# A change to a kernel

A Trainium2 kernel in raw Bass. Each change is traced through the code before it is run; then its result is given, and at the end why.

## The inputs

From the reference program:

~~~python
kernel_name = 'mk_xattn_ffn_d1_seqx_r8_f8f17d'
~~~

The reference program's inputs, by name, type and shape:

~~~text
x: float32 [2, 256, 256]
ctx_512: float32 [2, 512, 64]
L0_xattn_Wq: float32 [2048, 256]
L0_xattn_w_kc_q: float32 [16, 128, 192]
L0_xattn_w_kc_kv: float32 [16, 128, 64]
L0_xattn_W_qr: float32 [16, 192, 64]
L0_xattn_W_kr: float32 [16, 64, 64]
L0_xattn_Wo: float32 [256, 2048]
L0_ffn_gate_weight: float32 [32, 256]
L0_ffn_e_score_correction_bias: float32 [32]
L0_ffn_w1: float32 [32, 128, 256]
L0_ffn_w3: float32 [32, 128, 256]
L0_ffn_w2: float32 [32, 256, 128]
L0_ffn_ws1: float32 [128, 256]
L0_ffn_ws3: float32 [128, 256]
L0_ffn_ws2: float32 [256, 128]
~~~

## The kernel

This version passes the check below. Parts that the changes do not touch are left out, as marked.

~~~python
from contextlib import ExitStack
import numpy as np
import concourse.bass as bass
from concourse import mybir
ALU = mybir.AluOpType
ACT = mybir.ActivationFunctionType
AX = mybir.AxisListType
F32 = mybir.dt.float32
F32R = mybir.dt.float32r
U32 = mybir.dt.uint32
P = 128
B, S, D = 2, 256, 256
L, DC = 512, 64
H, K, R, CQ = 16, 128, 64, 192
T = B * S
TT = T // P
ND = D // P
LC = L // P
HALF = CQ // 2
E, G, GE, TOPG, TOPK, I = 32, 4, 8, 2, 4, 128
SCALE = 2.5
EPS = 1e-5
HG = 4
NG = H // HG
NPG = HG // 2
NP = H // 2
NQT = 3
TAIL = 2 * HALF - P
REST = HALF - TAIL
WM = HG * (D + CQ)
WG = NPG * NQT * P + NPG * P
WN = HG * (DC + D)
WGRP = WM + WG + WN
TILES = H * B * (S // P)
TPG = TILES // NG
WE = 2 * ND * I + D
NX = E + 1
BLK = 64
NU = E
DIR = 12
NG_U = NU - DIR
XG, XS, YS, GS = 4, 4, 4, 4
NK = TT * TOPK
C_LT, C_ONE, C_IOTA, C_PAD, C_VAL, C_TS, C_TI, C_END = 0, P, P + E, P + E + BLK, P + 2 * E + BLK, P + 2 * E + BLK + NK, \
    P + 3 * E + BLK + NK, P + 4 * E + BLK + NK
C_OV, C_END = C_END, C_END + E
SPL_M = 3
GRPS = TILES // 4
QR, PR = 3, 4
LOOK, ALAG, CLAG = 2, 5, 7
PACE = 3
BY_V = (1, 3)
def build(nc, x, ctx_kv, w_attn, w_gate, gate_bias, w_exp, rope_q, rope_kv, ident_in, iota_in, w_sh, moe_c, iota_t, xn_dram, y_dram, out):
    with ExitStack() as stack:
        def sb(name, shape, dt=F32):
            return stack.enter_context(nc.sbuf_tensor(name, shape, dt))
        def sem(name):
            return stack.enter_context(nc.semaphore(name))
        x_sb = sb("x_sb", [P, TT, D])
        xn = sb("xn", [P, TT, D])
        xnT = sb("xnT", [P, 2, ND, T], F32R)
        nmat = sb("nmat", [P, NP, D])
        rope = sb("rope", [P, NQT, 2, S])
        rtmp = sb("rtmp", [P, 4, T])
        kdup = sb("kdup", [P, 2, B * L], F32R)
        prob = sb("prob", [P, 3, L])
        pT = sb("pT", [P, PR, LC, S])
        ctmp = sb("ctmp", [P, 2, S])
        ctT = sb("ctT", [P, NP, T])
# ... lines 70 to 104 left out
        found = sb("found", [P, E])
        idx = sb("idx", [P, 2, NU], U32)
        eo = sb("eo", [P, E], U32)
        place = sb("place", [P, 2, NK], U32)
        placef = sb("placef", [P, 3, NK])
        wsum = sb("wsum", [P, TT, 3])
        wslot = sb("wslot", [P, DIR])
        tokf = sb("tokf", [P, DIR])
        shift = sb("shift", [P, TT, 1])
        stage = sb("stage", [P, NU])
        epsc = sb("epsc", [P, 1])
        warm = sb("warm", [P, 2])
        early = ExitStack()
        def sb_early(name, shape, dt=F32):
            return early.enter_context(nc.sbuf_tensor(name, shape, dt))
# ... lines 120 to 127 left out
        bank = [stack.enter_context(nc.psum_tensor(f"bank{i}", [P, 512], F32)) for i in range(8)]
# ... lines 129 to 144 left out
        cnt_ps = bank[7][0:E, 0:E]
        inv_ps = bank[7][0:BLK, 0:2 * NU]
        xt_ps = bank[3]
        hu_ps = bank[0:2]
        gt_ps = bank[6]
        acc_ps = (bank[4], bank[7])
        sw_ps = bank[7][0:BLK, D:D + 2 * DIR]
        yu_ps = (bank[2], bank[5])
        def half_of(g):
            return (g % 2) * WGRP
        def wq(g, i, dc):
            a = half_of(g) + i * (D + CQ) + dc * P
            return wring[:, a:a + P]
        def wkcq(g, i):
            a = half_of(g) + i * (D + CQ) + D
            return wring[:, a:a + CQ]
        def wqrT(g, j, k):
            a = half_of(g) + WM + (j * NQT + k) * P
            return wring[:, a:a + P]
        def wkrT(g, j):
            a = half_of(g) + WM + NPG * NQT * P + j * P
            return wring[:, a:a + P]
        def wkv(g, i):
            a = half_of(g) + WM + WG + i * DC
            return wring[:, a:a + DC]
        def woT(g, i):
            a = half_of(g) + WM + WG + HG * DC + i * D
            return wring[:, a:a + D]
        m_v = msplit[:, 0:2 * ND * NPG * NQT * P].rearrange("p (s d j k n) -> p s d j k n", s=2, d=ND, j=NPG, k=NQT)
        moe = kvtab[:, :, :, :].rearrange("p n a c -> p (n a c)")
        rt_flat = rtmp[:, :, :].rearrange("p a t -> p (a t)")
        w_shared = rt_flat[:, 0:WE]
        xT_f = kvr[:, :, :, :].rearrange("p n a c -> p (n a c)").rearrange("p (d t) -> p d t", d=ND)
        xraw_T = pT[:, :, :, :].rearrange("p r c s -> p (r c s)")[:, 0:ND * T].rearrange("p (d t) -> p d t", d=ND)
        lgT = masked[:, :, :].rearrange("p t e -> p (t e)")
        eq_v = prob[:, 0, :]
        sh_s, sh_g = prob[:, 1, :], prob[:, 2, :]
        ct_flat = ctT[:, :, :].rearrange("p n t -> p (n t)")
        ones = xnT[:, :, :, :].rearrange("p a d t -> p (a d t)")
        one_ov, one_st = ones[:, 0:T], ones[:, T:2 * T]
        one_both = ones[:, 0:2 * T].rearrange("p (s i e) -> p s i e", s=2, e=E)
        one_r = ones[:, 2 * T:4 * T].rearrange("p (i r) -> p i r", r=BLK)
        sel_a, sel_b, em_a = ct_flat[:, 4 * T:5 * T], ct_flat[:, 5 * T:6 * T], ct_flat[:, 6 * T:6 * T + T // 2]
        xg = rope[:, :, :, :].rearrange("p k a s -> p (k a) s")
        xTu = nmat[:, 0:XS, :].rearrange("p r (d q) -> p r d q", d=ND)
        yu = nmat[:, XS:XS + YS, :]
        kv_flat = kv[:, :, :].rearrange("p n c -> p (n c)")
        su = kv_flat[:, 0:2 * I].rearrange("p (r n) -> p r n", r=2)
        gu = kv_flat[:, 2 * I:4 * I].rearrange("p (r n) -> p r n", r=2)
        gTu = ctmp[:, :, :].rearrange("p a s -> p (a s)")[:, 0:GS * P].rearrange("p (r n) -> p r n", r=GS)
        one_hot = kdup[:, :, :].rearrange("p a t -> p (a t)").rearrange("p (r i t) -> p r i t", r=2, i=2)
        yd = xnT[:, :, :, :].rearrange("p a d t -> p (a d t)").rearrange("p (r i a d) -> p r i a d", r=2, i=2, a=2)
        tokens = rt_flat[:, 2 * T:3 * T]
        w_both = ct_flat[:, 6 * T:6 * T + 2 * NK * DIR].rearrange("p (s i e) -> p s i e", s=2, e=DIR)
        w_ov, w_st = w_both[:, 0, :, :], w_both[:, 1, :, :]
        y4 = ctT[:, :, :].rearrange("p n t -> p (n t)").rearrange("p (t k d) -> p t k d", t=TT, k=TOPK)
        iota_over = moe[:, C_OV:C_END]
        lower, ones_e, iota_b = moe[:, C_LT:C_ONE], moe[:, C_ONE:C_IOTA], moe[:, C_IOTA:C_PAD]
        pad_row, val_row = moe[:, C_PAD:C_VAL], moe[:, C_VAL:C_TS]
        tri_s, tri_i = moe[0:E, C_TS:C_TI], moe[0:E, C_TI:C_OV]
        probs = [prob[:, 0, :], prob[:, 1, :], prob[:, 2, :], xn[:, 0:2, :].rearrange("p t d -> p (t d)")]
        wide = xn[:, 2:4, :].rearrange("p t (s m) -> p t s m", s=2)
        def f(ap):
            return ap.bitcast(F32)
        d_x = sem("d_x"); d_kv = sem("d_kv"); d_const = sem("d_const"); d_rope = sem("d_rope"); d_gate = sem("d_gate")
        d_wm = [[sem(f"d_wm{i}_{j}") for j in range(HG)] for i in range(2)]
        d_wg = [sem(f"d_wg{i}") for i in range(2)]
        d_wn = [sem(f"d_wn{i}") for i in range(2)]
        d_ws = sem("d_ws")
        d_sh = sem("d_sh"); d_moe = sem("d_moe"); d_xn = [sem(f"d_xn{i}") for i in range(TT)]
        d_xg = [sem(f"d_xg{i}") for i in range(XG)]; d_yu = [sem(f"d_yu{i}") for i in range(YS // 2)]
        d_y4 = [sem(f"d_y4{i}") for i in range(TT * TOPK)]
        d_out = sem("d_out")
# ... lines 218 to 220 left out
        kv_roped = sem("kv_roped")
        xT_mm = sem("xT_mm"); xT_hi = sem("xT_hi"); xT_lo = sem("xT_lo")
        kT_mm = sem("kT_mm"); kT_hi = sem("kT_hi"); kT_lo = sem("kT_lo")
        wk_full = sem("wk_full"); wk_out = sem("wk_out"); m_lo = sem("m_lo")
        rope_a = sem("rope_a"); rope_p = sem("rope_p")
        q_lo = sem("q_lo")
        s_mm = sem("s_mm"); s_max = sem("s_max"); s_exp = sem("s_exp"); s_inv = sem("s_inv")
        t_mm = sem("t_mm"); t_out = sem("t_out"); t_outv = sem("t_outv")
        r_mm = sem("r_mm"); s_wide = sem("s_wide"); pv_mm = sem("pv_mm"); c_half = sem("c_half"); c_sum = sem("c_sum")
        o_mm = sem("o_mm"); x1_done = sem("x1_done"); x1_stat = sem("x1_stat"); x2_std = sem("x2_std"); x2_mv = sem("x2_mv"); x2_n = sem("x2_n")
        y_mm = sem("y_mm"); y_fa = sem("y_fa"); n_mm = sem("n_mm"); n_ev = sem("n_ev"); rs_done = sem("rs_done"); lg_n = sem("lg_n")
        gs_mm = sem("gs_mm"); gate_c = sem("gate_c")
        lgT_mm = sem("lgT_mm"); lgT_ev = sem("lgT_ev"); lg_mm = sem("lg_mm"); lg_sc = sem("lg_sc")
        sh1_mm = sem("sh1_mm"); sh3_mm = sem("sh3_mm"); sh_silu = sem("sh_silu"); sh_gated = sem("sh_gated")
        sh_mm = sem("sh_mm"); sh_sum = sem("sh_sum")
        em_done = sem("em_done"); cnt_mm = sem("cnt_mm"); rank_mm = sem("rank_mm"); ov_done = sem("ov_done")
        base_mm = sem("base_mm"); cmp_done = sem("cmp_done"); eo_mm = sem("eo_mm"); eo_done = sem("eo_done")
        st_done = sem("st_done"); ov_one = sem("ov_one"); r_done = sem("r_done")
        inv_mm = sem("inv_mm"); idx_done = sem("idx_done")
        placed = sem("placed")
        xt_mm = sem("xt_mm"); xt_ev = sem("xt_ev"); hu_mm = sem("hu_mm"); su_done = sem("su_done"); gu_done = sem("gu_done")
        gt_mm = sem("gt_mm"); gt_ev = sem("gt_ev"); yu_mm = sem("yu_mm"); yu_ev = sem("yu_ev")
        fill_in = sem("fill_in"); q_own = sem("q_own"); q_swap = sem("q_swap")
        d_iota = sem("d_iota"); w_one = sem("w_one"); sw_mm = sem("sw_mm"); sw_done = sem("sw_done")
        oh_done = sem("oh_done"); yd_hi = sem("yd_hi"); acc_mm = sem("acc_mm")
        fin = sem("fin")
        PLAN = [
            {2: "M0", 3: "M1", 4: "-P0 -P1 -P2 A0", 5: "-N0 -N1", 6: "B0", 7: "C0 G0", 8: "M2 M3", 9: "A1 G1", 10: "B1 R0 R1 R2", 11: "C1", 13: "N0", 15: "P0 P1 P2"},
            {0: "-N1", 3: "M0 M1", 6: "A0 B0 M2", 7: "G0 M3 C0", 9: "z0 A1 B1", 10: "R0 R1 R2", 11: "C1", 12: "G1", 14: "P0 P1", 15: "P2 N0"},
            {1: "-N1", 2: "M0", 3: "M1", 6: "A0 B0", 7: "M2 C0", 8: "G0 M3", 10: "A1 B1", 11: "R0 R1 R2 C1", 13: "N0", 14: "G1", 15: "N1"},
            {0: "-P0 -P1 -P2", 2: "O0 O1 O2 O3", 8: "O4", 11: "S0", 15: "O5 O6"},
        ]
        def steps(t):
            g = t // TPG
            for s in PLAN[g].get(t % TPG, "").split():
                yield (g, s[1], int(s[2])) if s[0] == "-" else (g + 1, s[0], int(s[1]))
        PROLOGUE = [(0, s[0], int(s[1])) for s in "W6 M0 W2 X0 M1 W3 A0 B0 x0 G0 C0 M2 W5 z0 M3 R0 K0 R1 R2 A1 B1 C1 G1".split()]
        SEQ = PROLOGUE + [s for t in range(TILES) for s in steps(t)]
        USED = [s for s in SEQ if s[1] in "MGABCN" or (s[1] in "RP" and s[2] == NQT - 1)]
        USE = {s: u for u, s in enumerate(USED)}
        BY_DVE = [(NPG * g + i, "xyz".index(kind)) for g, kind, i in SEQ if kind in "xyz"]
        BY_POOL = [(p, k) for p in range(NP) for k in range(NQT) if (p, k) not in BY_DVE]
        TURNED = [s for s in USED if s[1] in "ABC"]
        def use(g, kind, i):
            return USE[g, kind, i]
        N_DONE = [max(use(g, kind, i) for kind, i in (("N", 1), ("M", HG - 1), ("G", 1))) + 1 for g in range(NG)]
        Q_DONE = [[max(use(g, kind, j) for kind in "ABC") + 1 for j in range(NPG)] for g in range(NG)]
        def await_out(eng, t):
            n, r = divmod(t, 4)
            k = len([i for i in range(r + 1) if i in BY_V])
            if r + 1 > k or n:
                eng.wait_ge(t_out, (4 - len(BY_V)) * n + r + 1 - k)
            if k or (n and BY_V):
                eng.wait_ge(t_outv, len(BY_V) * n + k)
        def m_parts(u, i):
            src = work[u % 2][:, 0:ND * CQ].rearrange("p (d a n) -> p d a n", d=ND, a=2)
            j = i // 2
            hd = i % 2
            own = [m_v[:, s, :, j, hd, :].rearrange("p d (a n) -> p d a n", a=2) for s in range(2)]
            rest = [m_v[:, s, :, j, 2, :].rearrange("p d (a i n) -> p d a i n", a=2, i=2)[:, :, :, hd, :] for s in range(2)]
            return [(own[0], own[1], src[:, :, :, 0:TAIL]), (rest[0], rest[1], src[:, :, :, TAIL:HALF])]
        block = stack.enter_context(nc.Block())
        def rope_tile(eng, link, g, j, k, scratch):
            if g >= 1:
                eng.wait_ge(wk_full, use(g - 1, "RP"[j], 2) + 1)
            own, other = abuf[:, j, k, :], abuf[:, j, NQT + k, :]
            cos = rope[:, k, 0, :].unsqueeze(1).to_broadcast([P, B, S])
            sin = rope[:, k, 1, :].unsqueeze(1).to_broadcast([P, B, S])
            t0, t1 = rtmp[:, scratch, :], rtmp[:, scratch + 1, :]
            eng.tensor_tensor(t0.rearrange("p (b s) -> p b s", b=B), own.rearrange("p (b s) -> p b s", b=B), cos, ALU.mult)
            link(eng.tensor_tensor(t1.rearrange("p (b s) -> p b s", b=B), other.rearrange("p (b s) -> p b s", b=B), sin,
                                   ALU.mult))
            return eng.tensor_tensor(roped[:, j, k, :], t0, t1, ALU.add)
        def await_roped(eng, p, k):
            if (p, k) in BY_DVE:
                eng.wait_ge(rope_a, BY_DVE.index((p, k)) + 1)
            else:
                eng.wait_ge(rope_p, BY_POOL.index((p, k)) + 1)
        def await_ropes(eng):
            eng.wait_ge(rope_p, len(BY_POOL))
            if BY_DVE:
                eng.wait_ge(rope_a, len(BY_DVE))
        @block.sync
        def _(sp):
            sp.dma_start(x_sb[:, :, :], x).then_inc(d_x, 16)
            def load_group(g, part):
                if part[0] == "m":
                    a, n, s = int(part[1]) * (D + CQ), D + CQ, d_wm[g % 2][int(part[1])]
                else:
                    a, n, s = {"g": (WM, WG, d_wg[g % 2]), "n": (WM + WG, WN, d_wn[g % 2])}[part]
                sp.dma_start(wring[:, half_of(g) + a:half_of(g) + a + n], w_attn[g, :, a:a + n]).then_inc(s, 16)
# ... lines 312 to 316 left out
            sp.dma_start(kvtab[:, :, :, :], rope_kv).then_inc(d_kv, 16)
            sp.dma_start(rope[:, :, :, :], rope_q).then_inc(d_rope, 16)
            load_group(0, "g")
            load_group(0, "n")
# ... lines 321 to 331 left out
            def load_expert(e):
                sp.dma_start(wall[:, e * WE:(e + 1) * WE], w_exp[e]).then_inc(d_ws, 16)
            held = 0
            for n, end in enumerate((WGRP, 2 * WGRP, 2 * WGRP + SPL_M * 2 * WE, 2 * WGRP + SPL_M * 2 * WE + 4 * NQT * T)):
                if n == 0:
                    sp.wait_ge(wk_full, N_DONE[NG - 2])
                elif n == 1:
                    sp.wait_ge(wk_full, N_DONE[NG - 1])
                elif n == 2:
                    sp.wait_ge(wk_full, max(*Q_DONE[NG - 1], N_DONE[NG - 1]))
                else:
# ... lines 343 to 359 left out
            for j in range(NG_U // 2):
                sp.wait_ge(yu_ev, j + 1)
                r = 2 * j % YS
                sp.dma_start(y_dram[2 * j * P:(2 * j + 2) * P, :].rearrange("(r p) d -> p r d", r=2), yu[:, r:r + 2, :]) \
                  .then_inc(d_yu[j % (YS // 2)], 16)
            for tt in range(TT):
                sp.wait_ge(fin, tt + 1)
# ... lines 367 to 369 left out
        def _(pe):
            def split3(out_ap, a_hi, a_lo, b_hi, b_lo, first, last):
                pe.matmul(out_ap, a_hi, b_hi, start=first, stop=False)
                pe.matmul(out_ap, a_hi, b_lo, start=False, stop=False)
                return pe.matmul(out_ap, a_lo, b_hi, start=False, stop=last)
            def fill(n):
                for _ in range(n):
                    pe.matmul(pv_ps[:, 0:S], prob[:, 0, 0:P], prob[:, 0, 0:S], start=True, stop=True)
            def bank_free(u):
                if u >= 2:
                    g, kind, i = USED[u - 2]
                    if kind == "M":
                        pe.wait_ge(m_lo, HG * g + i + 1)
                    elif kind in "RP":
                        pe.wait_ge(q_lo, NPG * g + "RP".index(kind) + 1)
                    else:
                        pe.wait_ge(wk_out, u - 1)
                        if kind in "ABC":
                            pe.wait_ge(q_swap, TURNED.index((g, kind, i)) + 1)
            def step(g, kind, i):
# ... lines 390 to 418 left out
                elif kind in "RP":
# ... lines 420 to 428 left out
                    else:
                        pe.matmul(work[u % 2][:, :], gmat[:, j, i, :], roped[:, j, i, :],
                                  start=False, stop=True, skip_group_check=True).then_inc(wk_full, 1)
                elif kind == "W":
                    fill(i)
# ... lines 434 to 446 left out
                elif kind == "O":
                    pe.wait_ge(wk_out, len(USED))
                    pe.wait_ge(q_lo, NP)
                    pe.wait_ge(c_sum, 2 * i + 2)
# ... lines 451 to 456 left out
                elif kind == "S":
                    for tt in range(TT):
                        pe.matmul(o_ps[tt // 2][:, (tt % 2) * D:(tt % 2 + 1) * D], ident[:, :], x_sb[:, tt, :],
                                  start=False, stop=False, skip_group_check=True)
            def scores(t):
                n, hh, st = t // 4, (t // 2) % 2, t % 2
                p, b = divmod(n, 2)
                pe.wait_ge(q_lo, p + 1)
                if t == 0:
                    pe.wait_ge(kT_lo, 2)
                if t >= 3:
                    pe.wait_ge(s_exp, t - 2)
                q = qsp[:, p % QR, hh, b * S + st * P:b * S + (st + 1) * P]
                pe.matmul(s_ps[t % 3][:, :], q, kdup[:, 0, b * L:(b + 1) * L], start=True, stop=False)
                pe.matmul(s_ps[t % 3][:, :], q, kdup[:, 1, b * L:(b + 1) * L], start=False, stop=True) \
                  .then_inc(s_mm, 1)
            def transposes(t):
                pe.wait_ge(s_exp, t + 1)
                if t >= 2:
                    await_out(pe, t - 2)
                for lc in range(LC):
                    mm = pe.transpose(t_ps[t % 2][:, lc * P:(lc + 1) * P], probs[t % 4][:, lc * P:(lc + 1) * P],
                                      ident[:, :])
                mm.then_inc(t_mm, 1)
            def quotients(n):
                pe.wait_ge(s_wide, n + 1)
                for st in range(2):
                    mm = pe.transpose(pv_ps[:, S + st * P:S + (st + 1) * P], wide[:, n % 2, st, :], ident[:, :])
                mm.then_inc(r_mm, 1)
            def attend(n):
                b = n % 2
                await_out(pe, 4 * n + 3)
                if n >= 1:
                    pe.wait_ge(c_sum, n)
                for lc in range(LC):
                    for hh in range(2):
                        mm = pe.matmul(pv_ps[hh * DC:(hh + 1) * DC, 0:S], kvr[:, b * LC + lc, 0, :],
                                       pT[:, (2 * n + hh) % PR, lc, :], start=(lc == 0), stop=(lc == LC - 1))
                        if lc == LC - 1:
                            mm.then_inc(pv_mm, 1)
# ... lines 497 to 502 left out
            for t in range(TILES):
# ... lines 504 to 506 left out
                n, late = divmod(t - ALAG, 4)
                if late == 0 and n >= 0:
                    attend(n)
                if late == 1 and n >= 0:
                    quotients(n)
                for s in steps(t):
# ... lines 513 to 526 left out
            def rows_T(k, bank_of, rows, signal):
                for tt in range(2 * k, 2 * k + 2):
                    for dc in range(ND):
                        mm = pe.transpose(bank_of[k][:, (dc * 2 + tt % 2) * P:(dc * 2 + tt % 2 + 1) * P],
                                          rows[:, tt, dc * P:(dc + 1) * P], ident[:, :])
                mm.then_inc(signal, 1)
            def keep_busy(n):
                for _ in range(n):
                    pe.matmul(bank[0][:, :], kdup[:, 0, 0:P], kdup[:, 0, 0:L], start=True, stop=True)
            def logits_T(k):
                for dc in range(ND):
                    for tt in range(2 * k, 2 * k + 2):
                        mm = pe.matmul(lgT_ps[tt * E:(tt + 1) * E, :], gateT[:, dc, :], xraw_T[:, dc, tt * P:(tt + 1) * P],
                                       start=(dc == 0), stop=(dc == ND - 1))
                mm.then_inc(lgT_mm, 1)
            def slot_weights():
                pe.wait_ge(w_one, 2)
                for k in range(NK):
                    mm = pe.matmul(sw_ps, f(one_r[:, k, :]), w_both[:, :, k, :], start=(k == 0), stop=(k == NK - 1))
                mm.then_inc(sw_mm, 1)
            def combine(p):
                pe.wait_ge(yu_ev, NG_U // 2 + p + 1)
                pe.wait_ge(oh_done, p + 1)
                for i in range(2):
                    for hl in range(2):
                        for tt in range(TT):
                            mm = pe.matmul(acc_ps[tt // 2][:, (tt % 2) * D:(tt % 2 + 1) * D],
                                           one_hot[:, p % 2, i, tt * P:(tt + 1) * P], yd[:, p % 2, i, hl, :],
                                           start=(p == 0 and i == 0 and hl == 0 and tt % 2 == 0),
                                           stop=(p == DIR // 2 - 1 and i == 1 and hl == 1 and tt % 2 == 1), skip_group_check=True)
                mm.then_inc(acc_mm, 1)
            def x_rows(j):
                if j >= 1:
                    pe.wait_ge(xt_ev, j)
                for u in (2 * j, 2 * j + 1):
                    pe.wait_ge(d_xg[u % XG], 16 * (u // XG + 1))
                    for dc in range(ND):
                        mm = pe.transpose(xt_ps[:, (u % 2 * ND + dc) * P:(u % 2 * ND + dc + 1) * P],
                                          xg[:, u % XG, dc * P:(dc + 1) * P], ident[:, :])
                mm.then_inc(xt_mm, 1)
            def hidden(j):
                pe.wait_ge(xt_ev, j + 1)
                if j >= 2:
                    pe.wait_ge(gu_done, j - 1)
                for u in (2 * j, 2 * j + 1):
                    for dc in range(ND):
                        for s, w in enumerate((over_w[u], u * WE)):
                            mm = pe.matmul(hu_ps[j % 2][s * BLK:(s + 1) * BLK, (u % 2) * 2 * I:(u % 2 + 1) * 2 * I],
                                           xTu[:, u % XS, dc, s * BLK:(s + 1) * BLK],
                                           wall[:, bass.ds(w + dc * 2 * I, 2 * I)], start=(dc == 0), stop=(dc == ND - 1))
                mm.then_inc(hu_mm, 1)
            def g_rows(j):
                pe.wait_ge(gu_done, j + 1)
                if j >= 1:
                    pe.wait_ge(gt_ev, j)
                for i in range(2):
                    mm = pe.transpose(gt_ps[:, i * P:(i + 1) * P], gu[:, i, :], ident[:, :])
                mm.then_inc(gt_mm, 1)
            def out_rows(j):
                pe.wait_ge(gt_ev, j + 1)
                if j == 0:
                    pe.wait_ge(sh_sum, TT)
                if j >= 2:
                    pe.wait_ge(yu_ev, j - 1)
                for u in (2 * j, 2 * j + 1):
                    for s, w in enumerate((over_w[u], u * WE)):
                        mm = pe.matmul(yu_ps[j % 2][s * BLK:(s + 1) * BLK, (u % 2) * D:(u % 2 + 1) * D],
                                       gTu[:, u % GS, s * BLK:(s + 1) * BLK],
                                       wall[:, bass.ds(w + 2 * ND * I, D)], start=True, stop=True)
                mm.then_inc(yu_mm, 1)
            def shared_hidden(w, signal):
                for dc in range(ND):
                    a = dc * 2 * I + w * I
                    mm = pe.matmul(sh_ps[w][:, :], w_shared[:, a:a + I], xT_f[:, dc, :], start=(dc == 0), stop=(dc == ND - 1))
                mm.then_inc(signal, 1)
            def shared_out(k):
                for tt in range(2 * k, 2 * k + 2):
                    mm = pe.matmul(sy_ps[k][:, (tt % 2) * D:(tt % 2 + 1) * D], sh_g[:, tt * P:(tt + 1) * P],
                                   w_shared[:, 2 * ND * I:2 * ND * I + D], start=True, stop=True)
                mm.then_inc(sh_mm, 1)
            for k in range(TT // 2):
# ... lines 608 to 624 left out
            for tt in range(TT - 1):
                pe.matmul(rank_ps[:, (tt + 1) * E:], ones_e[:, 0:1].to_broadcast([P, P]),
                          emask[:, tt, :].unsqueeze(1).to_broadcast([P, TT - 1 - tt, E]),
                          start=(tt == 0), stop=False, skip_group_check=True)
            mm = pe.matmul(rank_ps, lower, emask[:, :, :].rearrange("p t e -> p (t e)"), start=False, stop=True,
                           skip_group_check=True)
            mm.then_inc(rank_mm, 1)
            pe.wait_ge(ov_done, 1)
            pe.matmul(base_ps, over[0:E, 2, 0:1].to_broadcast([E, P]), tri_s, start=True, stop=True).then_inc(base_mm, 1)
            pe.matmul(incl_ps, tri_i, over[0:E, 2, :], start=True, stop=True).then_inc(base_mm, 1)
            pe.wait_ge(cmp_done, 1)
            pe.matmul(eo_ps, ones_e[0:E, :], found[0:E, :], start=True, stop=True).then_inc(eo_mm, 1)
            keep_busy(9)
            pe.wait_ge(eo_done, 1)
            over_w = []
            for u in range(0, NU, 8):
                _, regs = nc.values_load_multi_w_load_instructions(
                    eo[0:1, u:u + 8], [mybir.EngineType.PE], min_val=0, max_val=(E - 1) * WE,
# ... lines 643 to 650 left out
                mm = pe.matmul(inv_ps, one_r[:, k, :], one_both[:, :, k, :], start=(k == 0), stop=(k == NK - 1))
            mm.then_inc(inv_mm, 1)
            pe.wait_ge(n_ev, TT // 2)
            pe.wait_ge(d_sh, 16)
            shared_hidden(0, sh1_mm)
            shared_hidden(1, sh3_mm)
            pe.wait_ge(d_ws, 16 * E)
            for j in range(NU // 2 + 3):
                if j == 1:
                    hidden(0)
                if j < NU // 2:
                    x_rows(j)
                if j == 0:
                    pe.wait_ge(sh_gated, 1)
                    shared_out(0)
                if j == 1:
                    shared_out(1)
                    slot_weights()
                if 2 <= j < NU // 2 + 2:
                    g_rows(j - 2)
                if 2 <= j <= NU // 2:
                    hidden(j - 1)
                if j == NU // 2 + 1:
                    out_rows(j - 2)
                if j - 3 >= NG_U // 2:
                    combine(j - 3 - NG_U // 2)
                if 2 <= j < NU // 2 + 1:
                    out_rows(j - 2)
        @block.scalar
        def _(act):
            act.wait_ge(ln_mv, TT)
            act.activation(std[:, 0:TT, 0], mv[:, 0:TT, 1], ACT.Sqrt, bias=epsc[:, :]).then_inc(ln_std, 1)
            act.activation(warm[:, 0:1], epsc[:, :], ACT.Exp)
            def step(g, kind, i):
                if kind in "MGABCN":
                    u = use(g, kind, i)
                    act.wait_ge(wk_full, u + 1)
                if kind == "M":
                    if g >= 1:
                        act.wait_ge(wk_full, Q_DONE[g - 1][i // 2])
                    parts = m_parts(u, i)
                    for dst, _, src in parts[:-1]:
                        act.copy(dst, src)
                    act.copy(parts[-1][0], parts[-1][2]).then_inc(wk_out, 1)
                elif kind == "G":
                    if g >= 1:
                        act.wait_ge(wk_full, use(g - 1, "RP"[i], 2) + 1)
                    act.copy(gmat[:, i, :, :].rearrange("p k n -> p (k n)"), work[u % 2][:, 0:NQT * P]).then_inc(wk_out, 1)
                elif kind == "N":
                    act.copy(nmat[:, NPG * g + i, :], work[u % 2][:, 0:D]).then_inc(wk_out, 1)
                elif kind in "ABC":
                    k = "ABC".index(kind)
                    if g >= 1:
                        await_roped(act, NPG * (g - 1) + i, k)
                    act.copy(abuf[:, i, k, :], work[u % 2][:, :]).then_inc(q_own, 1)
                    act.copy(abuf[0:TAIL, i, NQT + k, :], work[u % 2][TAIL:P, :]).then_inc(wk_out, 1)
                elif kind in "RP" and i == NQT - 1:
                    p = NPG * g + "RP".index(kind)
                    u = use(g, kind, i)
# ... lines 710 to 713 left out
                    act.copy(qsp[R:P, p % QR, 1, :], work[u % 2][R:P, :]).then_inc(wk_out, 1)
                elif kind == "X":
                    act.wait_ge(xT_mm, 1)
                    for dc in range(ND):
                        act.copy(xnT[:, 0, dc, :], t_ps[dc][:, :]).then_inc(xT_hi, 1)
                elif kind == "K":
                    act.wait_ge(kT_mm, 1)
                    for n in range(2):
                        act.copy(kdup[:, 0, n * L:(n + 1) * L], s_ps[n][:, :]).then_inc(kT_hi, 1)
            def exps(t):
                act.wait_ge(s_max, t + 1)
                if t >= 4:
                    act.wait_ge(t_mm, t - 3)
                act.activation(probs[t % 4], s_ps[t % 3][:, :], ACT.Exp, bias=nmax[:, t:t + 1],
                               accum_out=psum_e[:, t:t + 1]).then_inc(s_exp, 1)
            def prob_out(t):
                hb = t // 2
                act.wait_ge(t_mm, t + 1)
                if hb >= PR:
                    act.wait_ge(pv_mm, 2 * ((hb - PR) // 2) + 2)
                act.copy(pT[:, hb % PR, :, (t % 2) * P:(t % 2 + 1) * P],
                         t_ps[t % 2][:, :].rearrange("p (c q) -> p c q", c=LC)).then_inc(t_out, 1)
            def quotient_rows(n):
                act.wait_ge(r_mm, n + 1)
                if n >= 2:
                    act.wait_ge(c_sum, n - 1)
                act.copy(ctmp[:, n % 2, :], pv_ps[:, S:2 * S]).then_inc(c_half, 1)
# ... lines 741 to 744 left out
            for t in range(TILES):
# ... lines 746 to 748 left out
                n, late = divmod(t - CLAG, 4)
                if late == 0 and n >= 0:
                    quotient_rows(n)
                for s in steps(t):
# ... lines 753 to 766 left out
            def normal(tt):
                act.activation(xn[:, tt, :], x_sb[:, tt, :], ACT.Identity, bias=shift[:, tt, :], scale=rstd[:, TT + tt, :]) \
                   .then_inc(x2_n, 1)
# ... lines 770 to 783 left out
            def x_evict(j):
                act.wait_ge(xt_mm, j + 1)
                if j >= XS // 2:
                    act.wait_ge(hu_mm, j - XS // 2 + 1)
                r = 2 * j % XS
                act.copy(xTu[:, r:r + 2, :, :].rearrange("p r d q -> p (r d q)"), xt_ps[:, :]).then_inc(xt_ev, 1)
            def gT_evict(j):
                act.wait_ge(gt_mm, j + 1)
                if j >= GS // 2:
                    act.wait_ge(yu_mm, j - GS // 2 + 1)
                r = 2 * j % GS
                act.copy(gTu[:, r:r + 2, :].rearrange("p r n -> p (r n)"), gt_ps[:, 0:2 * P]).then_inc(gt_ev, 1)
            def silu(j):
                act.wait_ge(hu_mm, j + 1)
                if j >= 1:
                    act.wait_ge(gu_done, j)
                act.activation(su[:, :, :], hu_ps[j % 2][:, :].rearrange("p (r n) -> p r n", r=2)[:, :, 0:I], ACT.Silu) \
                   .then_inc(su_done, 1)
            def weighted_high(p):
                j = NG_U // 2 + p
                act.wait_ge(yu_mm, j + 1)
                act.wait_ge(sw_done, 2)
                if p >= 2:
                    act.wait_ge(acc_mm, p - 1)
                for i in range(2):
                    last = act.activation(yd[:, p % 2, i, 0, :], yu_ps[j % 2][:, i * D:(i + 1) * D], ACT.Copy,
                                          scale=wslot[:, 2 * p + i:2 * p + i + 1])
                last.then_inc(yd_hi, 1)
            for j in range(NU // 2 + 2):
                if j < NU // 2:
# ... lines 814 to 821 left out
        def _(dve):
            links = [0]
            def link(ins):
                links[0] += 1
                ins.then_inc(chain_v, 1)
                dve.wait_ge(chain_v, links[0])
            def norm_rows(o, got, signal):
                dve.wait_ge(got, 1)
                link(dve.reciprocal(rstd[:, o:o + TT, 0], std[:, o:o + TT, 0]))
                for tt in range(TT):
                    dve.tensor_scalar(xn[:, tt, :], x_sb[:, tt, :], mv[:, o + tt, 0:1], rstd[:, o + tt, :],
                                      ALU.subtract, ALU.mult).then_inc(signal, 1)
# ... lines 834 to 880 left out
            def row_max(t):
                dve.wait_ge(s_mm, t + 1)
                dve.tensor_reduce(nmax[:, t:t + 1], s_ps[t % 3][:, :], AX.X, ALU.max, negate=True).then_inc(s_max, 1)
            def inverse(n):
                dve.wait_ge(s_exp, 4 * n + 4)
                dve.reciprocal(rsum[:, 4 * n:4 * n + 4], psum_e[:, 4 * n:4 * n + 4]).then_inc(s_inv, 1)
                if n >= 2:
                    dve.wait_ge(r_mm, n - 1)
                dve.wait_ge(s_inv, n + 1)
                dve.tensor_copy(wide[:, n % 2, :, :].rearrange("p s (h d) -> p s h d", h=2),
                                rsum[:, 4 * n:4 * n + 4].rearrange("p (h s) -> p s h", h=2).unsqueeze(3).to_broadcast([P, 2, 2, DC])) \
                   .then_inc(s_wide, 1)
            def prob_out(t):
                hb = t // 2
                dve.wait_ge(t_mm, t + 1)
                if hb >= PR:
                    dve.wait_ge(pv_mm, 2 * ((hb - PR) // 2) + 2)
                dve.tensor_copy(pT[:, hb % PR, :, (t % 2) * P:(t % 2 + 1) * P],
                                t_ps[t % 2][:, :].rearrange("p (c q) -> p c q", c=LC)).then_inc(t_outv, 1)
            def ctx(n):
                p, b = divmod(n, 2)
                dve.wait_ge(pv_mm, 2 * n + 2)
                dve.wait_ge(c_half, n + 1)
                dve.tensor_tensor(ctT[:, p, b * S:(b + 1) * S], pv_ps[:, 0:S], ctmp[:, n % 2, :], ALU.mult).then_inc(c_sum, 1)
# ... lines 905 to 982 left out
            def top_weights():
                eq = eq_v.rearrange("p (t k e) -> p t k e", t=TT, k=TOPK)
                sel = sel_b.rearrange("p (t k e) -> p t k e", t=TT, k=TOPK)
                link(dve.tensor_tensor(sel, eq, sc[:, :, :].unsqueeze(2).to_broadcast([P, TT, TOPK, E]), ALU.mult))
                link(dve.tensor_reduce(topw[:, 0, :, :], sel, AX.X, ALU.add))
                link(dve.tensor_reduce(wsum[:, :, 0], topw[:, 0, :, :], AX.X, ALU.add))
                link(dve.tensor_scalar(wsum[:, :, 1], wsum[:, :, 0], 1e-20, None, ALU.add))
                link(dve.reciprocal(wsum[:, :, 2], wsum[:, :, 1]))
                link(dve.scalar_tensor_tensor(topw[:, 1, :, :], topw[:, 0, :, :], SCALE, wsum[:, :, 2:3].to_broadcast([P, TT, TOPK]),
                                              ALU.mult, ALU.mult))
# ... lines 993 to 1025 left out
            def places():
# ... lines 1027 to 1034 left out
                link(dve.tensor_tensor(placef[:, 1, :], placef[:, 1, :], pickr[:, 0, :], ALU.add))
                link(dve.scalar_tensor_tensor(topw[:, 0, :, :].rearrange("p t k -> p (t k)"), placef[:, 1, :], float(NG_U * P),
                                              topw[:, 1, :, :].rearrange("p t k -> p (t k)"), ALU.is_lt, ALU.mult))
                dve.tensor_scalar(place[:, 1, :], placef[:, 1, :], float(NG_U * P - 1), None, ALU.min).then_inc(placed, 1)
            def weight_ones():
                tw = topw[:, 1, :, :].rearrange("p t k -> p (t k)")
                link(dve.scalar_tensor_tensor(vals[:, :], pick[:, :], 4096.0, tw, ALU.is_ge, ALU.mult))
                dve.tensor_tensor(w_st, eq_v.rearrange("p (i e) -> p i e", e=E)[:, :, NG_U:NU],
                                  vals[:, :].unsqueeze(2).to_broadcast([P, NK, DIR]), ALU.mult).then_inc(w_one, 1)
                link(dve.tensor_tensor(w_ov, iota_over[:, NG_U:NU].unsqueeze(1).to_broadcast([P, NK, DIR]),
                                       pickr[:, 1, :].unsqueeze(2).to_broadcast([P, NK, DIR]), ALU.is_equal))
                dve.tensor_tensor(w_ov, w_ov, tw.unsqueeze(2).to_broadcast([P, NK, DIR]), ALU.mult).then_inc(w_one, 1)
                link(dve.tensor_copy(tokf[:, :], idx[:, 1, NG_U:NU]))
            def hot_rows(p):
                if p == 0:
                    dve.wait_ge(d_iota, 16)
                    dve.wait_ge(sw_mm, 1)
                    for n in range(2):
                        dve.tensor_copy(wslot[n * BLK:(n + 1) * BLK, :], sw_ps[:, n * DIR:(n + 1) * DIR]).then_inc(sw_done, 1)
                    dve.wait_ge(sw_done, 2)
                if p >= 2:
                    dve.wait_ge(acc_mm, p - 1)
                for i in range(2):
                    mm = dve.tensor_scalar(one_hot[:, p % 2, i, :], tokens, tokf[:, 2 * p + i:2 * p + i + 1], None, ALU.is_equal)
                mm.then_inc(oh_done, 1)
            def weighted_rows(p):
                j = NG_U // 2 + p
                dve.wait_ge(yu_mm, j + 1)
                if p >= 2:
                    dve.wait_ge(acc_mm, p - 1)
                dve.wait_ge(yd_hi, p + 1)
                for i in range(2):
                    last = dve.scalar_tensor_tensor(yd[:, p % 2, i, 1, :], yu_ps[j % 2][:, i * D:(i + 1) * D], wslot[:, 2 * p + i:2 * p + i + 1],
                                                    yd[:, p % 2, i, 0, :].bitcast(F32), ALU.mult, ALU.subtract)
                last.then_inc(yu_ev, 1)
            def add_rows(lo, hi):
                for i in range(lo, hi):
                    tt, k = divmod(i, TOPK)
                    dve.wait_ge(d_y4[i], 16)
                    link(dve.scalar_tensor_tensor(x_sb[:, tt, :], y4[:, tt, k, :], topw[:, 0, tt, k:k + 1], x_sb[:, tt, :],
                                                  ALU.mult, ALU.add))
            def tables():
                dve.wait_ge(inv_mm, 1)
                for n in range(2):
                    last = dve.tensor_copy(stage[n * BLK:(n + 1) * BLK, :], inv_ps[:, n * NU:(n + 1) * NU])
                link(last)
                link(dve.scalar_tensor_tensor(found[:, :], stage[:, :], 0.0, pad_row, ALU.is_equal, ALU.mult))
                link(dve.scalar_tensor_tensor(idx[:, 0, :], stage[:, :], -1.0, found[:, :], ALU.add, ALU.add))
                dve.tensor_scalar(idx[:, 1, :], idx[:, 0, :], T - 1, None, ALU.bitwise_and).then_inc(idx_done, 1)
            def gated(j):
                dve.wait_ge(su_done, j + 1)
                if j >= 1:
                    dve.wait_ge(gt_mm, j)
                dve.tensor_tensor(gu[:, :, :], hu_ps[j % 2][:, :].rearrange("p (r n) -> p r n", r=2)[:, :, I:2 * I], su[:, :, :],
                                  ALU.mult).then_inc(gu_done, 1)
            def y_evict(j):
                dve.wait_ge(yu_mm, j + 1)
                r = 2 * j % YS
                if j >= YS // 2:
                    dve.wait_ge(d_yu[j % (YS // 2)], 16 * (j // (YS // 2)))
                dve.tensor_copy(yu[:, r:r + 2, :].rearrange("p r n -> p (r n)"), yu_ps[j % 2][:, :]).then_inc(yu_ev, 1)
            dve.wait_ge(d_gate, 48)
            dve.wait_ge(d_moe, 16)
# ... lines 1098 to 1103 left out
            dve.tensor_tensor(sh_g, sh_ps[1][:, :], sh_s, ALU.mult).then_inc(sh_gated, 1)
            weight_ones()
            places()
            def shared_sum(k):
                dve.wait_ge(sh_mm, k + 1)
                for tt in range(2 * k, 2 * k + 2):
                    dve.tensor_tensor(x_sb[:, tt, :], sy_ps[k][:, (tt % 2) * D:(tt % 2 + 1) * D], x_sb[:, tt, :], ALU.add) \
                       .then_inc(sh_sum, 1)
            shared_sum(0)
            for j in range(1, NU // 2 + 2):
                if j <= NU // 2:
                    gated(j - 1)
                if j == 1:
                    shared_sum(1)
                if j - 2 >= NG_U // 2 - 1 and j - 1 - NG_U // 2 < DIR // 2:
                    hot_rows(j - 1 - NG_U // 2)
                if 2 <= j < NG_U // 2 + 2:
                    y_evict(j - 2)
                elif j >= 2:
                    weighted_rows(j - 2 - NG_U // 2)
                if j - 4 >= NG_U // 2:
                    p = j - 4 - NG_U // 2
                    add_rows(PACE * p, PACE * (p + 1))
            add_rows(PACE * (DIR // 2 - 2), NK)
            dve.wait_ge(acc_mm, DIR // 2)
            for tt in range(TT):
                dve.tensor_tensor(x_sb[:, tt, :], acc_ps[tt // 2][:, (tt % 2) * D:(tt % 2 + 1) * D], x_sb[:, tt, :], ALU.add) \
                   .then_inc(fin, 1)
        @block.gpsimd
        def _(pool):
            links = [0]
            def link(ins):
                links[0] += 1
                ins.then_inc(chain_p, 1)
                pool.wait_ge(chain_p, links[0])
            pool.wait_ge(d_kv, 32)
            hd = DC // 2
            for b in range(B):
                rows = slice(b * LC, (b + 1) * LC)
                pool.tensor_tensor(kvr[:, rows, 0, :], kv[:, rows, :], kvtab[:, :, 0, :], ALU.mult)
                pool.tensor_tensor(kvr[:, rows, 1, 0:hd], kv[:, rows, hd:DC], kvtab[:, :, 1, 0:hd], ALU.mult)
                link(pool.tensor_tensor(kvr[:, rows, 1, hd:DC], kv[:, rows, 0:hd], kvtab[:, :, 1, hd:DC], ALU.mult))
            link(pool.tensor_tensor(kvr[:, :, 0, :], kvr[:, :, 0, :], kvr[:, :, 1, :], ALU.add))
            pool.tensor_copy(kvr[:, :, 1, :], kvr[:, :, 0, :]).then_inc(kv_roped, 1)
            def ropes(g, j):
                p = NPG * g + j
                for k in range(NQT):
                    if (p, k) in BY_DVE:
                        continue
                    pool.wait_ge(wk_out, use(g, "ABC"[k], j) + 1)
                    pool.wait_ge(q_swap, TURNED.index((g, "ABC"[k], j)) + 1)
                    rope_tile(pool, link, g, j, k, 2).then_inc(rope_p, 1)
                    await_roped(pool, p, k)
            pool.wait_ge(d_rope, 16)
            for g in range(NG):
                for j in range(NPG):
                    ropes(g, j)
            def gather(u):
                if u >= XG:
                    pool.wait_ge(xt_mm, (u - XG) // 2 + 1)
                pool.indirect_dma_start(xg[:, u % XG, :], None, xn_dram, bass.IndirectOffsetOnAxis(idx[:, 1, u:u + 1], 0)) \
                    .then_inc(d_xg[u % XG], 16)
            def collect(tt, k):
                i = tt * TOPK + k
                pool.indirect_dma_start(y4[:, tt, k, :], None, y_dram, bass.IndirectOffsetOnAxis(place[:, 1, i:i + 1], 0)) \
                    .then_inc(d_y4[i], 16)
            for tt in range(TT):
                pool.wait_ge(d_xn[tt], 16)
            pool.wait_ge(idx_done, 1)
            for u in range(XG):
                gather(u)
            for u in range(XG, NU):
                gather(u)
            pool.wait_ge(placed, 1)
            for r in range(YS // 2):
                pool.wait_ge(d_yu[r], 16 * (NG_U // YS))
            G2 = NG_U // 2
            gates = {0: (acc_mm, 1), 1: (yu_mm, G2 + 2), 3: (hu_mm, G2 + 4), 5: (yu_mm, G2 + 3), 6: (hu_mm, G2 + 5), 8: (yu_mm, G2 + 4),
                     9: (hu_mm, G2 + 6), 11: (yu_mm, G2 + 5)}
            for i in range(NK):
                if i in gates:
                    pool.wait_ge(*gates[i])
                collect(*divmod(i, TOPK))
def rope_tables(length, dim):
    inv = (np.float32(1.0) / np.float32(10000.0) ** (np.arange(0, dim, 2, dtype=np.float32) / np.float32(dim)))
    f = np.arange(length, dtype=np.float32)[:, None] * inv.astype(np.float32)[None, :]
    return np.repeat(np.sin(f), 2, axis=-1), np.repeat(np.cos(f), 2, axis=-1)
def tile_rows():
    own = [[(h, a * HALF + i) for a in range(2) for i in range(TAIL)] for h in range(2)]
    rest = [(h, a * HALF + TAIL + i) for a in range(2) for h in range(2) for i in range(REST)]
    return [np.array(t) for t in (own[0], own[1], rest)]
def kernel(x, ctx_512, L0_xattn_Wq, L0_xattn_w_kc_q, L0_xattn_w_kc_kv, L0_xattn_W_qr, L0_xattn_W_kr, L0_xattn_Wo,
           L0_ffn_gate_weight, L0_ffn_e_score_correction_bias, L0_ffn_w1, L0_ffn_w3, L0_ffn_w2, L0_ffn_ws1,
           L0_ffn_ws3, L0_ffn_ws2):
    import concourse.bacc as bacc
    from concourse.bass_utils import run_bass_kernel_spmd
    a = np.asarray
    c = np.ascontiguousarray
    f32 = np.float32
    x_l = c(a(x).reshape(TT, P, D).transpose(1, 0, 2))
    kv_l = c(a(ctx_512).reshape(B * LC, P, DC).transpose(1, 0, 2))
    w_attn = np.zeros((NG, P, WGRP), f32)
    wq = a(L0_xattn_Wq).reshape(NG, HG, K, D)
    wkcq = a(L0_xattn_w_kc_q).reshape(NG, HG, K, CQ)
    w_attn[:, :, 0:WM] = np.concatenate([wq, wkcq], axis=3).transpose(0, 2, 1, 3).reshape(NG, K, WM)
    wqr, wkr = a(L0_xattn_W_qr), a(L0_xattn_W_kr)
# ... lines 1210 to 1226 left out
    def expert(w1, w3, w2):
        up = np.stack([w.transpose(0, 2, 1).reshape(-1, ND, P, I) for w in (w1, w3)], 3)
        return np.concatenate([up.transpose(0, 2, 1, 3, 4).reshape(-1, P, 2 * ND * I), w2.transpose(0, 2, 1)], axis=2)
# ... lines 1230 to 1246 left out
    row = np.arange(P)[:, None]
    moe_c[:, C_PAD:C_VAL] = TOPK * T + 1 + np.arange(NU) * P + row
    tk = np.arange(NK)
    moe_c[:, C_VAL:C_TS] = (tk % TOPK) * T + (tk // TOPK) * P + row + 1
    moe_c[0:E, C_TS:C_TI] = np.triu(np.ones((E, E), f32), 1)
    moe_c[0:E, C_TI:C_OV] = np.triu(np.ones((E, E), f32))
    moe_c[:, C_OV:C_END] = BLK * (1 + np.arange(E))
    nc = bacc.Bacc("TRN2", target_bir_lowering=False, num_devices=1)
    arrays = {"x": x_l, "ctx_kv": kv_l, "w_attn": w_attn, "w_gate": gate_l, "gate_bias": bias_l, "w_exp": c(w_exp),
              "rope_q": rope_q, "rope_kv": rope_kv, "ident": ident, "iota": iota, "w_sh": c(w_sh), "moe_c": moe_c,
              "iota_t": c(np.broadcast_to(np.arange(T, dtype=f32), (P, T)))}
    aps = [nc.dram_tensor(f"in_{n}", v.shape, mybir.dt.from_np(v.dtype), kind="ExternalInput").ap()
           for n, v in arrays.items()]
    xn_dram = nc.dram_tensor("xn_rows", (T, D), F32, kind="Internal").ap()
    y_dram = nc.dram_tensor("y_rows", (NG_U * P, D), F32, kind="Internal").ap()
    out = nc.dram_tensor("out_rows", (T, D), F32, kind="ExternalOutput").ap()
# ... lines 1263 to 1266 left out
~~~

## The check

Each version is built for the chip and then run in the instruction-level simulator with its race detector on. The run must end, and the outputs must be finite and agree with the reference within bounds. A version can fail by a data race, a semaphore race, a deadlock, NaN or inf, wrong values, a read of memory that it has not written, or a refusal by the build. The simulator fills memory that was never written with NaN and refuses most reads of bytes that still belong to an earlier tile.

## Change 1, to the kernel above

~~~diff
--- before.py
+++ after.py
@@ -37,9 +37,9 @@
 NX = E + 1
 BLK = 64
 NU = E
-DIR = 12
+DIR = 10
 NG_U = NU - DIR
-XG, XS, YS, GS = 4, 4, 4, 4
+XG, XS, YS, GS = 16, 4, 4, 4
 NK = TT * TOPK
 C_LT, C_ONE, C_IOTA, C_PAD, C_VAL, C_TS, C_TI, C_END = 0, P, P + E, P + E + BLK, P + 2 * E + BLK, P + 2 * E + BLK + NK, \
     P + 3 * E + BLK + NK, P + 4 * E + BLK + NK
@@ -185,7 +185,7 @@
         one_both = ones[:, 0:2 * T].rearrange("p (s i e) -> p s i e", s=2, e=E)
         one_r = ones[:, 2 * T:4 * T].rearrange("p (i r) -> p i r", r=BLK)
         sel_a, sel_b, em_a = ct_flat[:, 4 * T:5 * T], ct_flat[:, 5 * T:6 * T], ct_flat[:, 6 * T:6 * T + T // 2]
-        xg = rope[:, :, :, :].rearrange("p k a s -> p (k a) s")
+        xg = pT[:, :, :, :].rearrange("p r c s -> p (r c) s")
         xTu = nmat[:, 0:XS, :].rearrange("p r (d q) -> p r d q", d=ND)
         yu = nmat[:, XS:XS + YS, :]
         kv_flat = kv[:, :, :].rearrange("p n c -> p (n c)")
@@ -242,7 +242,7 @@
         gt_mm = sem("gt_mm"); gt_ev = sem("gt_ev"); yu_mm = sem("yu_mm"); yu_ev = sem("yu_ev")
         fill_in = sem("fill_in"); q_own = sem("q_own"); q_swap = sem("q_swap")
         d_iota = sem("d_iota"); w_one = sem("w_one"); sw_mm = sem("sw_mm"); sw_done = sem("sw_done")
-        oh_done = sem("oh_done"); yd_hi = sem("yd_hi"); acc_mm = sem("acc_mm")
+        acc_end = sem("acc_end"); oh_done = sem("oh_done"); yd_hi = sem("yd_hi"); acc_mm = sem("acc_mm")
         fin = sem("fin")
         PLAN = [
             {2: "M0", 3: "M1", 4: "-P0 -P1 -P2 A0", 5: "-N0 -N1", 6: "B0", 7: "C0 G0", 8: "M2 M3", 9: "A1 G1", 10: "B1 R0 R1 R2", 11: "C1", 13: "N0", 15: "P0 P1 P2"},
@@ -552,9 +552,19 @@
                         for tt in range(TT):
                             mm = pe.matmul(acc_ps[tt // 2][:, (tt % 2) * D:(tt % 2 + 1) * D],
                                            one_hot[:, p % 2, i, tt * P:(tt + 1) * P], yd[:, p % 2, i, hl, :],
-                                           start=(p == 0 and i == 0 and hl == 0 and tt % 2 == 0),
-                                           stop=(p == DIR // 2 - 1 and i == 1 and hl == 1 and tt % 2 == 1), skip_group_check=True)
+                                           start=(p == 0 and i == 0 and hl == 0 and tt % 2 == 0), stop=False, skip_group_check=True)
                 mm.then_inc(acc_mm, 1)
+            def combine_last(p):
+                pe.wait_ge(yu_ev, NG_U // 2 + p + 1)
+                pe.wait_ge(oh_done, p + 1)
+                for tt in range(TT):
+                    for i in range(2):
+                        for hl in range(2):
+                            mm = pe.matmul(acc_ps[tt // 2][:, (tt % 2) * D:(tt % 2 + 1) * D],
+                                           one_hot[:, p % 2, i, tt * P:(tt + 1) * P], yd[:, p % 2, i, hl, :],
+                                           start=False, stop=(i == 1 and hl == 1 and tt % 2 == 1), skip_group_check=True)
+                    if tt % 2 == 1:
+                        mm.then_inc(acc_end, 1)
             def x_rows(j):
                 if j >= 1:
                     pe.wait_ge(xt_ev, j)
@@ -672,7 +682,9 @@
                     hidden(j - 1)
                 if j == NU // 2 + 1:
                     out_rows(j - 2)
-                if j - 3 >= NG_U // 2:
+                if j == NU // 2 + 2:
+                    combine_last(DIR // 2 - 1)
+                elif j - 3 >= NG_U // 2:
                     combine(j - 3 - NG_U // 2)
                 if 2 <= j < NU // 2 + 1:
                     out_rows(j - 2)
@@ -1125,8 +1137,8 @@
                     p = j - 4 - NG_U // 2
                     add_rows(PACE * p, PACE * (p + 1))
             add_rows(PACE * (DIR // 2 - 2), NK)
-            dve.wait_ge(acc_mm, DIR // 2)
             for tt in range(TT):
+                dve.wait_ge(acc_end, tt // 2 + 1)
                 dve.tensor_tensor(x_sb[:, tt, :], acc_ps[tt // 2][:, (tt % 2) * D:(tt % 2 + 1) * D], x_sb[:, tt, :], ALU.add) \
                    .then_inc(fin, 1)
         @block.gpsimd
@@ -1170,19 +1182,13 @@
             for tt in range(TT):
                 pool.wait_ge(d_xn[tt], 16)
             pool.wait_ge(idx_done, 1)
-            for u in range(XG):
-                gather(u)
-            for u in range(XG, NU):
+            for u in range(NU):
                 gather(u)
             pool.wait_ge(placed, 1)
             for r in range(YS // 2):
-                pool.wait_ge(d_yu[r], 16 * (NG_U // YS))
-            G2 = NG_U // 2
-            gates = {0: (acc_mm, 1), 1: (yu_mm, G2 + 2), 3: (hu_mm, G2 + 4), 5: (yu_mm, G2 + 3), 6: (hu_mm, G2 + 5), 8: (yu_mm, G2 + 4),
-                     9: (hu_mm, G2 + 6), 11: (yu_mm, G2 + 5)}
+                pool.wait_ge(d_yu[r], 16 * len(range(r, NG_U // 2, YS // 2)))
+            pool.wait_ge(sw_mm, 1)
             for i in range(NK):
-                if i in gates:
-                    pool.wait_ge(*gates[i])
                 collect(*divmod(i, TOPK))
 def rope_tables(length, dim):
     inv = (np.float32(1.0) / np.float32(10000.0) ** (np.arange(0, dim, 2, dtype=np.float32) / np.float32(dim)))
~~~

### Trace

1. Hunks in order.
- `DIR` 12→10, so `NG_U` 20→22, `NG_U // 2` = 11, `DIR // 2` = 5, and `y_dram` has 22·128 rows. `XG` 4→16 gives 16 `d_xg` semaphores.
- `xg` moves from `rope` to `pT`, viewed as [P, PR·LC = 16, S = 256].
- New semaphore `acc_end`.
- `combine` loses its stop flag; new `combine_last` writes `acc_ps` (banks 4, 7) and increments `acc_end`.
- The PE loop calls `combine_last(4)` at j = 18.
- The final DVE adds wait on `acc_end` instead of `acc_mm`.
- Pool: one gather loop, new `d_yu` counts, a wait on `sw_mm`, and the `gates` waits before `collect` removed.

2. The new `xg`. It has 16 slots of 256 floats, equal to D. Earlier users of `pT` are `prob_out` (writes), `attend` (PE reads) and `xraw_T` (elements 0..1024, slots 0..3, read by `logits_T`). Could a gather overwrite these while they are still read? The gathers follow `pool.wait_ge(idx_done, 1)`. `idx_done` comes from `tables()`, which waits `inv_mm`. That matmul stands after `attend` and the routing matmuls on PE, and the routing depends on the logits. The Trainium skill, "TensorE: Matmul & The Clock Gate", states that matmuls complete in program order. The call sites of `logits_T` and the writer of `xraw_T` are left out. The printed chain puts all of these before `idx_done`.

3. Slot reuse in `gather`.
- u = 16 waits `xt_mm >= 1`, meaning `x_rows(0)` has read slots 0 and 1.
- u = 31 waits `xt_mm >= 8`, meaning `x_rows(7)` has read slots 14 and 15.
- `x_rows(8)` waits `d_xg[0] >= 32`. The second DMA on that semaphore is issued only after the first value, 16, was waited on by PE.

Both the overwrite and the semaphore counts are ordered.

4. `d_yu` counts. SP stores j = 0..10 on `d_yu[j % 2]`: six on slot 0 (96), five on slot 1 (80). The new expression gives `range(0, 11, 2)` = 6 and `range(1, 11, 2)` = 5, so both match. `y_evict(10)` waits `d_yu[0] >= 80`, the stores 0, 2, 4, 6, 8, before overwriting `yu[0:2]`. With both totals reached, all 22·128 rows are in `y_dram`, and `place` is clamped to `NG_U * P - 1`.

5. Removed `gates` and the bytes of `y4`. `collect` writes `y4`, which covers all of `ctT`: 16 rows of 256 floats, 4096 in total. Its aliases:
- `sel_a` 2048..2560, `sel_b` 2560..3072 and `em_a` 3072..3328.
- `w_both` from 3072, with length 2·16·10 = 320.

`w_both` is read by PE in `slot_weights`, which ends in `mm.then_inc(sw_mm, 1)`. The new `pool.wait_ge(sw_mm, 1)` orders `collect` 12 and 13 after it. That read itself follows `pe.wait_ge(w_one, 2)`, so the DVE writes come earlier too. `sel_b` is used in `top_weights`, whose steps are linked, and `weight_ones` consumes its result before `places()` raises `placed`. The `d_yu` waits also put Pool after `y_evict(10)`, which is far behind those linked DVE steps. Reads of `ctT` by step O precede routing on PE. The uses of `sel_a` and `em_a` are left out. Each `d_y4[i]` is used once, and `add_rows` waits for 16. No printed access to `ctT` loses its ordering.

6. Is there a cycle through `add_rows`? On DVE, `y_evict(j - 2)` runs for j = 2..12 and `weighted_rows(0..4)` for j = 13..17. `add_rows` runs when j − 4 ≥ 11:
- j = 15: rows 0..3.
- j = 16: rows 3..6.
- j = 17: rows 6..9.

The tail call is `add_rows(3·3 = 9, 16)`, so every row is added once. `collect` needs only `placed`, `d_yu` (from DVE j ≤ 12), `sw_mm` (PE j = 1) and the last gather (`xt_mm >= 8`). All of these come before DVE j = 15, so there is no cycle.

7. The PE loop and counts. j runs 0..18. `combine(p)` runs for j = 14..17, p = 0..3, and `acc_mm` reaches 4. Then `combine_last(4)` runs at j = 18.
- The remaining waits on `acc_mm` are `p - 1` for p = 2..4, at most 3, in `hot_rows`, `weighted_rows` and `weighted_high`.
- `hot_rows(j - 12)` runs for j ≥ 12 and j − 12 < 5, so `oh_done` reaches 5.
- `yu_ev` reaches 11 + 5 = 16, which is what `combine_last(4)` waits for.
- `combine(0)` at j = 14 needs `yu_ev >= 12`, from `weighted_rows(0)`. That needs `yu_mm >= 12`, from `out_rows(11)` at PE j = 13.
- `combine(3)` at j = 17 needs `yu_mm >= 15`, from `out_rows(14)` at j = 16.
- `out_rows(15)` at j = 17 needs `yu_ev >= 14`, from `weighted_rows(2)`, which needs `acc_mm >= 1`, given at j = 14.
- `hot_rows(4)` at DVE j = 16 needs `acc_mm >= 3`, from `combine(2)` at PE j = 16. That needs `yu_ev >= 14` (DVE j = 15) and `gu_done >= 15` for `g_rows(14)`, both earlier on DVE.

The ACT loop body that calls `weighted_high` is left out. The printed waits can all be met.

8. Parities. `weighted_rows(p)` and `weighted_high(p)` read `yu_ps[(11 + p) % 2]`, the same index that `out_rows(j)` writes with j = 11 + p. `yd` and `one_hot` use `p % 2` for both writer and reader. `out_rows(j)` waits `yu_ev >= j - 1` before reusing a bank. The DVE read follows `yd_hi`, so ACT and DVE do not overlap on that bank. The odd `NG_U // 2` shifts nothing.

9. Accumulation in `combine_last`. All its matmuls have `start=False` and add onto columns written since `combine(0)`, where tt = 0 and tt = 2 carry the start for banks 4 and 7. Each tt gets four matmuls, as before. `stop` is set at tt = 1 and tt = 3, once per bank. The Trainium skill, "PSUM — Partial Sum Buffer", states that the last-matmul flag does not change accumulation. `sw_ps` in bank 7 is read in `hot_rows(0)` before `oh_done` reaches 1, which `combine(0)` waits for.

10. Bank collision at the tail. `acc_end` = 1 fires after tt = 1, the last write to bank 4. DVE then reads bank 4 for tt = 0, 1 while PE writes bank 7, a different bank. tt = 2, 3 wait `acc_end >= 2`. `acc_end` has a single incrementing engine. The last `add_rows` write to `x_sb` is linked before these adds.

11. Resources. Thirteen semaphores are added. The printed ones number about 135 afterwards, against the 256 on the core, of which some are reserved; a few declarations are left out. `wslot` and `tokf` shrink, and `sw_ps` narrows to 20 columns.

12. Weighing. No printed line yields a fault. The riskiest new access is `collect` writing `y4` over `w_both` without the gates, and `pool.wait_ge(sw_mm, 1)` closes it. Next is the gather into `pT`, closed by `pool.wait_ge(idx_done, 1)`. Remaining doubt lies in the omitted ACT loop and routing lines. The version is expected to pass.

Verdict before the run: it passes the check (chance of passing: 85 in 100).

### Result

The version passed the check. It also gave the right result on a Trainium2 chip.

## Why change 1 passed

A near version failed with a data race:

~~~text
PsumBankConflict: PSUM bank conflict (core 0): DVE READ(bank4) and the earlier PE WRITE(bank4) both use PSUM bank 4, partitions 0-31, and nothing orders them: the earlier instruction is PE instruction #1319 and engine DVE is only synchronized with PE instructions through #1315.
Prior Instruction I-2830 :  PE Matmult out=[dt.float32@bank4_set+256:[[512, 128], [1, 256]]] in=[dt.float32r@xnT_set+768:[[2048, 128], [1, 256]], dt.float32r@kdup_set+640:[[2048, 128], [1, 128]]] start_tensor_calc=False stop_tensor_calc=True tile_size=(128, 128) tile_position=(0, 0)  update:S[acc_tt]++1
[cut]
~~~

From that version to this one:

~~~diff
--- before.py
+++ after.py
@@ -243,5 +243,5 @@
         fill_in = sem("fill_in"); q_own = sem("q_own"); q_swap = sem("q_swap")
         d_iota = sem("d_iota"); w_one = sem("w_one"); sw_mm = sem("sw_mm"); sw_done = sem("sw_done")
-        acc_tt = sem("acc_tt"); oh_done = sem("oh_done"); yd_hi = sem("yd_hi"); acc_mm = sem("acc_mm")
+        acc_end = sem("acc_end"); oh_done = sem("oh_done"); yd_hi = sem("yd_hi"); acc_mm = sem("acc_mm")
         fin = sem("fin")
         PLAN = [
@@ -564,5 +564,6 @@
                                            one_hot[:, p % 2, i, tt * P:(tt + 1) * P], yd[:, p % 2, i, hl, :],
                                            start=False, stop=(i == 1 and hl == 1 and tt % 2 == 1), skip_group_check=True)
-                    mm.then_inc(acc_tt, 1)
+                    if tt % 2 == 1:
+                        mm.then_inc(acc_end, 1)
             def x_rows(j):
                 if j >= 1:
@@ -1138,5 +1139,5 @@
             add_rows(PACE * (DIR // 2 - 2), NK)
             for tt in range(TT):
-                dve.wait_ge(acc_tt, tt + 1)
+                dve.wait_ge(acc_end, tt // 2 + 1)
                 dve.tensor_tensor(x_sb[:, tt, :], acc_ps[tt // 2][:, (tt % 2) * D:(tt % 2 + 1) * D], x_sb[:, tt, :], ALU.add) \
                    .then_inc(fin, 1)
~~~

The tightest place is the tail, where DVE starts reading `acc_ps` while `combine_last` is still writing. `acc_ps[tt // 2]` puts tt = 0 and 1 in bank 4 (columns 0..256 and 256..512) and tt = 2 and 3 in bank 7. The Trainium skill, "PSUM — Partial Sum Buffer", states that two engines on one bank and quadrant collide even at disjoint columns, so the guard must cover the whole bank. The lines `if tt % 2 == 1:` / `mm.then_inc(acc_end, 1)` signal only after a bank's last matmul, and `dve.wait_ge(acc_end, tt // 2 + 1)` holds the reads of tt = 0, 1 until value 1 and those of tt = 2, 3 until value 2.

The near version ran `mm.then_inc(acc_tt, 1)` after every tt and waited `dve.wait_ge(acc_tt, tt + 1)`. The message names I-2830, writing `bank4_set+256` with `stop_tensor_calc=True`: the last matmul of tt = 1. It is PE instruction #1319, while DVE is synchronized only through #1315, a gap of four, the 2 × 2 matmuls of one tt. The add for tt = 1 waits for value 2, which I-2830 itself raises, so the DVE read is the add for tt = 0, released at value 1 while PE still writes the other half of bank 4. The earlier kernel was protected by `dve.wait_ge(acc_mm, DIR // 2)`.

The trace in hindsight. Step 10 decided it: it placed the first `acc_end` increment after the last write to bank 4 and the second after bank 7, the very ordering the near version lacked. One count is false: step 11 gives about 135 printed semaphores after the change, but they number 143. Step 12 ranked the `y4` and `pT` overwrites as riskiest and did not list the bank guard. Steps 2, 5, 7 and 11 rested partly on left-out lines (the `logits_T` calls and `xraw_T` writer, the uses of `sel_a` and `em_a`, the ACT loop, some semaphore declarations). The pass with the race detector on settles those doubts for the simulator, and the chip run gave the right result.

To carry over. When a single final wait on PSUM results is split into finer waits so that reading starts early, map each output slice to its bank and check that each increment follows the last matmul into that bank, not merely into the columns being read.
